# A change to a kernel

A Trainium2 kernel in Tile for eight cores. Each change is traced through the code before it is run; then its result is given, and at the end why.

## The inputs

From the reference program:

~~~python
kernel_name = 'mk_macaron_d1_jaxref_r8_73753b'
_drawn_inputs = setup_float32
def setup_float32(seed: int=0):
    np.random.seed(seed)
    _w = jnp.asarray
    def _L0_attn_setup():
        import jax, jax.numpy as jnp
        import numpy as np
        D_MODEL = 128
        N_HEADS = 16
        HEAD_DIM = D_MODEL // N_HEADS
        def alibi_slopes(n_heads):
            base = 2.0 ** (-8.0 / n_heads)
            return jnp.asarray([base ** i for i in range(1, n_heads + 1)], dtype=jnp.float32)
        key = jax.random.key(0)
        kx, kq, kk, kv, ko = jax.random.split(key, 5)
        B, T = (2, 256)
        scale = 0.02
        x = jax.random.normal(kx, (B, T, D_MODEL), dtype=jnp.float32)
        Wq = jax.random.normal(kq, (D_MODEL, D_MODEL), dtype=jnp.float32) * scale
        Wk = jax.random.normal(kk, (D_MODEL, D_MODEL), dtype=jnp.float32) * scale
        Wv = jax.random.normal(kv, (D_MODEL, D_MODEL), dtype=jnp.float32) * scale
        Wo = jax.random.normal(ko, (D_MODEL, D_MODEL), dtype=jnp.float32) * scale
        return {'x': x, 'Wq': Wq, 'Wk': Wk, 'Wv': Wv, 'Wo': Wo}
    _L0_attn_in = _L0_attn_setup()
    def _L0_ffn_setup():
        import jax, jax.numpy as jnp
        import numpy as np
        B, S, D, E, F = (2, 256, 128, 8, 512)
        key = jax.random.key(0)
        ks = jax.random.split(key, 4)
        return {'hidden_states': jax.random.normal(ks[0], (B, S, D), dtype=jnp.float32), 'Wr': jax.random.normal(ks[1], (D, E), dtype=jnp.float32) * (1.0 / np.sqrt(D)), 'W1': jax.random.normal(ks[2], (E, D, F), dtype=jnp.float32) * (1.0 / np.sqrt(D)), 'b1': jnp.zeros((E, F), dtype=jnp.float32), 'W2': jax.random.normal(ks[3], (E, F, D), dtype=jnp.float32) * (1.0 / np.sqrt(F)), 'b2': jnp.zeros((E, D), dtype=jnp.float32)}
    _L0_ffn_in = _L0_ffn_setup()
    _d = {'L0_attn_x': _L0_attn_in['x'], 'L0_attn_Wq': _L0_attn_in['Wq'], 'L0_attn_Wk': _L0_attn_in['Wk'], 'L0_attn_Wv': _L0_attn_in['Wv'], 'L0_attn_Wo': _L0_attn_in['Wo'], 'L0_ffn_Wr': _L0_ffn_in['Wr'], 'L0_ffn_W1': _L0_ffn_in['W1'], 'L0_ffn_b1': _L0_ffn_in['b1'], 'L0_ffn_W2': _L0_ffn_in['W2'], 'L0_ffn_b2': _L0_ffn_in['b2']}
    _x0 = _d['L0_attn_x']
    _d['L0_attn_x'] = jax.random.normal(jax.random.fold_in(jax.random.key(0), 1), (16, 256, 128), dtype=_x0.dtype)
    del _x0
    return _d
def setup_float32(seed=0):
    import zlib
    import numpy as np
    out = dict(_drawn_inputs(seed))
    spreads = {'L0_ffn_b1': (0.0, 0.292), 'L0_ffn_b2': (0.0, 0.1)}
    factors = {'L0_attn_Wq': 8.0, 'L0_attn_Wk': 8.0, 'L0_attn_Wv': 3.007, 'L0_attn_Wo': 3.046}
    for name, (base, spread) in spreads.items():
        noise = np.random.default_rng([zlib.crc32(name.encode()), seed]).standard_normal(out[name].shape)
        drawn = base * np.exp(spread * noise) if base else spread * noise
        out[name] = jnp.asarray(drawn.astype(out[name].dtype))
    for name, factor in factors.items():
        out[name] = (out[name] * factor).astype(out[name].dtype)
    return out
def setup_inputs():
    return {k: jnp.asarray(v).astype(jnp.bfloat16) for k, v in setup_float32(0).items()}
~~~

## The kernel

This version passes the check below.

~~~python
import numpy as np
import ml_dtypes
from concourse import mybir
from concourse.libnrt import PhysicalAddress
from concourse.replica_groups import get_dma_mask_from_physical, logical_to_physical_core_id
F32 = mybir.dt.float32
F16 = mybir.dt.float16
BF = mybir.dt.bfloat16
ALU = mybir.AluOpType
ACT = mybir.ActivationFunctionType
AX = mybir.AxisListType
SHARD = (("core_a", "core_b", "hbm"), None, None)
D, E, F, H, T, C = 128, 8, 512, 16, 256, 64
EPS = 1e-5
SCALE = 8.0 ** -0.5
CAP = 64.0
def input_shard_spec():
    return {"L0_attn_x": SHARD}
def make_tables():
    p = np.arange(128)
    t = {}
    slots = np.broadcast_to(np.arange(512, dtype=np.float32), (128, 512))
    ones = np.ones((128, 128), np.float32)
    e8 = np.zeros((128, 512), np.float32)
    for e in range(E):
        e8[e, e * C:(e + 1) * C] = 1.0
    ec = np.zeros((128, 16), np.float32)
    ec[0] = np.tile(np.arange(E) * C, 2)
    upper = (p[:, None] < p[None, :]).astype(np.float32)
    desc = np.arange(E, 0, -1, dtype=np.float32)[None, :].repeat(128, 0)
    t["hbf"] = np.concatenate([np.eye(128), upper, ones, ec, desc], axis=1).astype(ml_dtypes.bfloat16)
    t["h16"] = np.concatenate([slots, e8, np.eye(128)], axis=1).astype(np.float16)
    t["f32"] = np.concatenate([np.eye(128), np.full((128, 128), -SCALE / 2)], axis=1).astype(np.float32)
    pos = np.arange(T)
    feat = np.zeros((18, T), np.float32)
    feat[0] = 1.0
    feat[1] = pos
    for m in range(16):
        feat[2 + m] = pos // 16 == m
    aq = np.zeros((18, 4, 128), np.float32)
    ak = np.zeros((18, 4, 128), np.float32)
    for h in range(H):
        g, j = divmod(h, 4)
        s = (2.0 ** (-8.0 / H)) ** (h + 1) / SCALE
        hi = float(np.float16(s))
        lo = float(np.float16(s - hi))
        r = 32 * j + 8
        aq[0, g, r], aq[0, g, r + 1], aq[1, g, r + 2], aq[1, g, r + 3] = hi, lo, -1.0, -1.0
        ak[1, g, r], ak[1, g, r + 1], ak[0, g, r + 2], ak[0, g, r + 3] = 1.0, 1.0, hi, lo
        for half in range(2):
            for m in range(8):
                aq[2 + 8 * half + m, g, r + 4 + 8 * half + m] = 1.0
                ak[2 + 8 * half + m + 1:2 + 8 * half + 8, g, r + 4 + 8 * half + m] = -30000.0
    t["qc"] = np.einsum("fgm,ft->mgt", aq, feat).astype(np.float16)
    t["kc"] = np.einsum("fgm,ft->mgt", ak, feat).astype(np.float16)
    t["cf"] = np.concatenate([feat, ak.reshape(18, 512)], axis=1).astype(np.float16)
    return t
def kernel(tc, ins, outs):
    nc = tc.nc
    x, out = ins["L0_attn_x"], outs[0]
    tab = {k: nc.inline_tensor(v, name="tab_" + k) for k, v in make_tables().items()}
    from contextlib import ExitStack
    with ExitStack() as es:
        cst = es.enter_context(tc.sbuf_pool(name="cst", bufs=1))
        wkp = es.enter_context(tc.sbuf_pool(name="wk", bufs=1))
        pbig = es.enter_context(tc.psum_pool(name="pbig", bufs=2))
        psm = es.enter_context(tc.psum_pool(name="psm", bufs=1))
        class Wk:
            def __init__(self, b):
                self.b = b
            def tile(self, shape, dt, name, **kw):
                return wkp.tile(shape, dt, name=f"{name}_{self.b}", **kw)
        def big():
            return pbig.tile([128, 2, 512], F32, name="big")
        def bank(kind, b, shape, dt=F32):
            return psm.tile(shape, dt, name=f"{kind}{b}")
        zero = cst.tile([128, 256], BF, name="zero")
        nc.vector.memset(zero[:], 0.0)
        xin = cst.tile([128, 2, 2, D], BF, name="xin")
        nc.sync.dma_start(out=xin[:].rearrange("p b t d -> p b (t d)"), in_=x.rearrange("b (p t) d -> p b (t d)", p=128))
        hbf = cst.tile([128, 408], BF, name="hbf")
        nc.sync.dma_start(out=hbf[:], in_=tab["hbf"][:])
        wr = cst.tile([128, E], BF, name="wr")
        nc.scalar.dma_start(out=wr[:], in_=ins["L0_ffn_Wr"][:, :])
        h16 = cst.tile([128, 1152], F16, name="h16")
        nc.scalar.dma_start(out=h16[:], in_=tab["h16"][:])
        b1f = cst.tile([128, F], BF, name="b1f")
        b2f = cst.tile([128, D], BF, name="b2f")
        nc.vector.memset(b1f[:], 0.0)
        nc.vector.memset(b2f[:], 0.0)
        nc.sync.dma_start(out=b1f[0:E, :], in_=ins["L0_ffn_b1"][:, :])
        w1 = cst.tile([128, E, F], BF, name="w1")
        w2 = cst.tile([128, E, 4, D], BF, name="w2")
        for k in range(2):
            s = slice(4 * k, 4 * k + 4)
            nc.sync.dma_start(out=w1[:, s, :], in_=ins["L0_ffn_W1"][s].rearrange("e d f -> d e f"))
        nc.sync.dma_start(out=b2f[0:E, :], in_=ins["L0_ffn_b2"][:, :])
        for k in range(2):
            s = slice(4 * k, 4 * k + 4)
            nc.sync.dma_start(out=w2[:, s].rearrange("p e c d -> p e (c d)"), in_=ins["L0_ffn_W2"][s].rearrange("e (p c) d -> p e (c d)", p=128))
        watt = cst.tile([128, 4, D], BF, name="watt")
        for i, n in enumerate(("Wq", "Wk", "Wv", "Wo")):
            nc.sync.dma_start(out=watt[:, i], in_=ins["L0_attn_" + n][:, :])
        cf = cst.tile([18, T + 512], F16, name="cf")
        nc.sync.dma_start(out=cf[:], in_=tab["cf"][:])
        f32t = cst.tile([128, 256], F32, name="f32t")
        nc.sync.dma_start(out=f32t[:], in_=tab["f32"][:])
        qkc = [cst.tile([128, 4, T], F16, name=f"qkc{i}") for i in range(2)]
        for i in range(2):
            nc.sync.dma_start(out=qkc[i][:], in_=tab["qk"[i] + "c"][:])
        identbf, upper, onesbf = hbf[:, 0:128], hbf[:, 128:256], hbf[:, 256:384]
        ec, desc = hbf[:, 384:400], hbf[:, 400:408]
        slots, e8, id16 = h16[:, 0:512], h16[:, 512:1024], h16[:, 1024:1152]
        ident32, bnd = f32t[:, 0:128], f32t[:, 128:256]
        feat = cf[:, 0:T]
        acon = cf[:, T:].rearrange("r (g m) -> r g m", g=4)
        neghalf = cst.tile([128, 2], F32, name="neghalf")
        nc.gpsimd.memset(neghalf[:], -0.5)
        warm = cst.tile([128, 1], F32, name="warm")
        nc.gpsimd.memset(warm[:], 0.0)
        nc.scalar.activation(warm[:], warm[:], ACT.Gelu)
        wrf = cst.tile([128, E], F32, name="wrf")
        wrc = cst.tile([128, E], F32, name="wrc")
        wrh = cst.tile([128, E], BF, name="wrh")
        wrl = cst.tile([128, E], BF, name="wrl")
        ones32 = cst.tile([128, 128], F32, name="ones32")
        nc.gpsimd.memset(ones32[:], 1.0 / D)
        nc.vector.tensor_copy(wrf[:], wr[:])
        cm = bank("s", 1, [128, E])
        nc.tensor.matmul(cm[:], lhsT=ones32[:], rhs=wrf[:], start=True, stop=True)
        nc.vector.tensor_tensor(wrc[:], wrf[:], cm[:], ALU.subtract)
        nc.vector.tensor_copy(wrh[:], wrc[:])
        nc.vector.tensor_tensor(wrl[:], wrc[:], wrh[:], ALU.subtract)
        st = [dict(wk=Wk(b)) for b in range(2)]
        def norm_stats(b, src):
            wk = st[b]["wk"]
            bst = wk.tile([128, 2, 6], F32, name="bst")
            mv = wk.tile([128, 2, 2], F32, name="mv")
            for t in range(2):
                nc.vector.bn_stats(bst[:, t], src[:, t])
                nc.vector.bn_aggr(mv[:, t], bst[:, t])
            rstd = wk.tile([128, 2], F32, name="rstd")
            ve = wk.tile([128, 2], F32, name="ve")
            nc.vector.tensor_scalar(ve[:], mv[:, :, 1], EPS, None, ALU.add)
            nc.gpsimd.tensor_tensor(rstd[:], ve[:], neghalf[:], ALU.pow)
            xn = wk.tile([128, 2, D], F16, name="xn")
            for t in range(2):
                nc.vector.tensor_scalar(xn[:, t], src[:, t], mv[:, t, 0:1], rstd[:, t:t + 1], ALU.subtract, ALU.mult)
            return rstd, xn
        def f_logits(b, src, first):
            z_ = st[b]
            wk = z_["wk"]
            xtp = bank("m", b, [128, 2, 128], BF if first else F32)
            xt = wk.tile([128, 2, 128], BF if first else F32, name="xtb" if first else "xtf")
            for t in range(2):
                nc.tensor.transpose(xtp[:, t], src[:, t], identbf if first else ident32)
            nc.vector.tensor_copy(xt[:], xtp[:])
            yield
            sm = bank("s", b, [128, 5, E])
            lg = sm[:, 0:2]
            for t in range(2):
                if first:
                    nc.tensor.matmul(lg[:, t], lhsT=xt[:, t], rhs=wrh[:], start=True, stop=False)
                    nc.tensor.matmul(lg[:, t], lhsT=xt[:, t], rhs=wrl[:], start=False, stop=True)
                else:
                    nc.tensor.matmul(lg[:, t], lhsT=xt[:, t], rhs=wrc[:], start=True, stop=True)
            mx = wk.tile([128, 2], F32, name="mx")
            nc.vector.tensor_reduce(mx[:], lg[:], AX.X, ALU.max)
            tie = wk.tile([128, 2, E], F32, name="tie")
            for t in range(2):
                nc.vector.scalar_tensor_tensor(tie[:, t], lg[:, t], mx[:, t:t + 1], desc, ALU.is_equal, ALU.mult)
            tm = wk.tile([128, 2], F32, name="tm")
            nc.vector.tensor_reduce(tm[:], tie[:], AX.X, ALU.max)
            oh = wk.tile([128, 2, E], BF, name="oh")
            nc.vector.tensor_tensor(oh[:], tie[:], tm[:].unsqueeze(2).broadcast_to([128, 2, E]), ALU.is_equal)
            z_.update(sm=sm, lg=lg, mx=mx, oh=oh)
            yield
        def f_slots(b, src):
            z_ = st[b]
            wk, oh = z_["wk"], z_["oh"]
            rk = z_["sm"][:, 2:4]
            rkf = rk.rearrange("p t e -> p (t e)")
            nc.tensor.matmul(rkf, lhsT=onesbf[0:1, :], rhs=ec[0:1, :], start=True, stop=False)
            nc.tensor.matmul(rkf, lhsT=upper, rhs=oh[:].rearrange("p t e -> p (t e)"), start=False, stop=False)
            nc.tensor.matmul(rk[:, 1], lhsT=onesbf, rhs=oh[:, 0], start=False, stop=True)
            sel = wk.tile([128, 2, E], F32, name="sel")
            slot = wk.tile([128, 2], F32, name="slot")
            nc.vector.tensor_tensor(sel[:], rk[:], oh[:], ALU.mult)
            nc.vector.tensor_reduce(slot[:], sel[:], AX.X, ALU.add)
            gat = wk.tile([128, 2, 512], F16, name="gat")
            for t in range(2):
                nc.vector.tensor_scalar(gat[:, t], slots, slot[:, t:t + 1], None, ALU.is_equal)
            z_["gat"] = gat
        def f_norm(b, src):
            st[b]["rstd"], st[b]["xn"] = norm_stats(b, src)
        def f_gather(b):
            z_ = st[b]
            xgp = bank("m", b, [128, 512])
            for t in range(2):
                nc.tensor.matmul(xgp[:], lhsT=z_["xn"][:, t], rhs=z_["gat"][:, t], start=(t == 0), stop=(t == 1))
            xg = z_["wk"].tile([128, 512], F16, name="xg")
            nc.scalar.activation(xg[:], xgp[:], ACT.Copy)
            z_["xg"] = xg
        def f_weight(b):
            z_ = st[b]
            wk = z_["wk"]
            z = wk.tile([128, 2, E], F32, name="z")
            nc.vector.tensor_tensor(z[:], z_["lg"][:], z_["mx"][:].unsqueeze(2).broadcast_to([128, 2, E]), ALU.subtract)
            th = wk.tile([128, 2, E], F32, name="th")
            nc.vector.tensor_tensor(z[:], z[:], z_["rstd"][:].unsqueeze(2).broadcast_to([128, 2, E]), ALU.mult)
            nc.scalar.activation(th[:], z[:], ACT.Tanh, scale=0.5)
            den = wk.tile([128, 2, E], F32, name="den")
            se = wk.tile([128, 2], F32, name="se")
            wgt = wk.tile([128, 2], F32, name="wgt")
            nc.vector.tensor_scalar(den[:], th[:], -0.5, 0.5, ALU.mult, ALU.add)
            nc.vector.reciprocal(den[:], den[:])
            nc.vector.scalar_tensor_tensor(th[:].rearrange("p t e -> p (t e)"), th[:].rearrange("p t e -> p (t e)"), 1.0, den[:].rearrange("p t e -> p (t e)"), ALU.add, ALU.mult)
            nc.vector.tensor_reduce(se[:], th[:], AX.X, ALU.add)
            nc.vector.reciprocal(wgt[:], se[:])
            z_["wgt"] = wgt
        def f_back(b):
            z_ = st[b]
            gtp = bank("s", b, [128, 4, 2, 128], F16)
            gt = z_["wk"].tile([128, 4, 256], F16, name="gt")
            for k in range(4):
                for t in range(2):
                    nc.tensor.transpose(gtp[:, k, t], z_["gat"][:, t, k * 128:(k + 1) * 128], id16)
            for k in range(2):
                nc.vector.tensor_copy(gt[:, 2 * k:2 * k + 2], gtp[:, 2 * k:2 * k + 2].rearrange("p k t n -> p k (t n)"))
            z_["gt"] = gt
        def keep_warm(pre, n):
            for _ in range(n):
                nc.tensor.matmul(pre[:, 0, 0:256], lhsT=zero[:, 0:128], rhs=zero[:], start=True, stop=True)
        def f_bias1(b, pr, pre=None):
            pre = pre or big()
            for i in range(2):
                nc.tensor.matmul(pre[:, i], lhsT=b1f[:, 2 * pr + i::4], rhs=e8, start=True, stop=False)
            st[b]["pre"] = st[b].get("pre", {})
            st[b]["pre"][pr] = pre
        def f_up(b, pr):
            z_ = st[b]
            if pr == 0:
                z_["hid"] = z_["wk"].tile([128, 4, 512], BF, name="hid")
            pre = z_["pre"][pr]
            for i in range(2):
                c = 2 * pr + i
                for e in range(E):
                    s = slice(e * C, (e + 1) * C)
                    nc.tensor.matmul(pre[:, i, s], lhsT=w1[:, e, c::4], rhs=z_["xg"][:, s], start=False, stop=(e == E - 1))
            nc.scalar.activation(z_["hid"][:, 2 * pr:2 * pr + 2, :], pre[:], ACT.Gelu)
        def f_down(b, pr, act=False):
            z_ = st[b]
            if pr == 0:
                z_["yp"] = bank("m", b, [128, 4, D])
                for k in range(4):
                    nc.tensor.matmul(z_["yp"][:, k], lhsT=e8[:, k * 128:(k + 1) * 128], rhs=b2f[:], start=(k == 0), stop=False)
            yp = z_["yp"]
            for k in range(4):
                for c in (2 * pr, 2 * pr + 1):
                    for i in range(2):
                        e = 2 * k + i
                        nc.tensor.matmul(yp[64 * i:64 * i + 64, k], lhsT=z_["hid"][:, c, e * C:(e + 1) * C], rhs=w2[:, e, c], start=False, stop=(c == 3 and k == 3))
            if pr == 1:
                z_["y"] = z_["wk"].tile([128, 4, D], BF, name="y")
                if act:
                    nc.scalar.activation(z_["y"][:], yp[:], ACT.Copy)
                else:
                    nc.vector.tensor_copy(z_["y"][:], yp[:])
        def f_scatter(b, src, dst):
            z_ = st[b]
            op = bank("s", b, [128, 2, D])
            for t in range(2):
                for k in range(4):
                    nc.tensor.matmul(op[:, t], lhsT=z_["gt"][:, k, t * 128:(t + 1) * 128], rhs=z_["y"][:, k], start=(k == 0), stop=(k == 3))
            for t in range(2):
                nc.vector.scalar_tensor_tensor(dst[:, t], op[:, t], z_["wgt"][:, t:t + 1], src[:, t], ALU.mult, ALU.add)
        def load_exp(b):
            nc.scalar.activation(warm[:], st[b]["hid"][:, 3, 511:512], ACT.Exp, scale=0.0)
        def load_gelu(b):
            nc.scalar.activation(warm[:], st[b]["pt"][7][:, 1, 2, 127:128], ACT.Gelu, scale=0.0)
        wqk = cst.tile([128, 2, 4, 4, 32], F16, name="wqk")
        wvo = cst.tile([128, 2, D], BF, name="wvo")
        vaug = [cst.tile([128, 2, H, 9], BF, name=f"vaug{b}") for b in range(2)]
        nc.gpsimd.memset(wqk[:], 0.0)
        for b in range(2):
            nc.gpsimd.memset(vaug[b][:], 1.0)
        def a_prep():
            wtp = bank("s", 1, [128, 4, D], BF)
            for i in range(4):
                nc.tensor.transpose(wtp[:, i], watt[:, i], identbf)
            for i in range(2):
                nc.vector.tensor_copy(wqk[:, i, :, :, 0:8], wtp[:, i].rearrange("p (g j r) -> p g j r", g=4, j=4))
            nc.vector.tensor_copy(wvo[:], wtp[:, 2:4])
        def a_norm(b, src):
            z_ = st[b]
            wk = z_["wk"]
            _, xn = norm_stats(b, src)
            xtp = bank("s", b, [128, 2, 128], F16)
            for t in range(2):
                nc.tensor.transpose(xtp[:, t], xn[:, t], id16)
            xt = wk.tile([128, T], F16, name="xta")
            nc.vector.tensor_copy(xt[:].rearrange("d (p t) -> d t p", t=2), xtp[:])
            z_["xt"] = xt
        def a_const(b):
            z_ = st[b]
            z_["qkp"] = [pbig.tile([128, 4, T], F32, name="big") for i in range(2)]
            for g in range(4):
                nc.tensor.matmul(z_["qkp"][1][:, g], lhsT=acon[:, g], rhs=feat, start=(g % 2 == 0), stop=False)
            for _ in range(7):
                nc.tensor.matmul(z_["qkp"][0][:, 0], lhsT=zero[:, 0:128], rhs=zero[:], start=True, stop=True)
        def a_proj(b):
            z_ = st[b]
            wk, xt = z_["wk"], z_["xt"]
            nat = bank("m", b, [128, 2, 2, H, 8])
            for kt in range(2):
                nc.tensor.matmul(nat[:, kt], lhsT=xt[:, kt * 128:(kt + 1) * 128], rhs=wqk[:, :, :, :, 0:8].rearrange("p i g j r -> p i (g j) r"), start=True, stop=True)
            sq = wk.tile([128, 2, 2, H, 8], F32, name="sq")
            nc.scalar.activation(sq[:], nat[:], ACT.Square)
            n2 = wk.tile([128, 2, 2, H], F32, name="n2")
            nm = wk.tile([128, 2], F32, name="nm")
            nc.vector.tensor_reduce(n2[:], sq[:], AX.X, ALU.add)
            nc.vector.tensor_reduce(nm[:], n2[:].rearrange("p k i h -> p i k h"), AX.XY, ALU.max)
            z_["qk"] = [wk.tile([128, 4, T], F16, name=f"qk{i}") for i in range(2)]
            for hf in range(2):
                gs = slice(2 * hf, 2 * hf + 2)
                for i in range(2):
                    pp = z_["qkp"][i]
                    for g in range(2 * hf, 2 * hf + 2):
                        nc.tensor.matmul(pp[:, g], lhsT=wqk[:, i, g].rearrange("p j r -> p (j r)"), rhs=xt[:], start=(i == 0), stop=(i == 0 or g % 2 == 1))
                    if i == 0:
                        nc.vector.tensor_tensor(z_["qk"][i][:, gs], pp[:, gs], qkc[i][:, gs], ALU.add)
                    else:
                        nc.scalar.activation(z_["qk"][i][:, gs], pp[:, gs], ACT.Copy)
            vp = bank("s", b, [128, 2, D])
            for kt in range(2):
                nc.tensor.matmul(vp[:, kt], lhsT=xt[:, kt * 128:(kt + 1) * 128], rhs=wvo[:, 0], start=True, stop=True)
            nc.scalar.activation(vaug[b][:, :, :, 0:8], vp[:].rearrange("p k (h r) -> p k h r", h=H), ACT.Copy)
            z_["nm"] = nm
        def a_proj_late(b):
            z_ = st[b]
            wk, xt = z_["wk"], z_["xt"]
            nat = bank("m", b, [128, 2, 2, H, 8])
            for kt in range(2):
                nc.tensor.matmul(nat[:, kt], lhsT=xt[:, kt * 128:(kt + 1) * 128], rhs=wqk[:, :, :, :, 0:8].rearrange("p i g j r -> p i (g j) r"), start=True, stop=True)
            vp = bank("s", b, [128, 2, D])
            for kt in range(2):
                nc.tensor.matmul(vp[:, kt], lhsT=xt[:, kt * 128:(kt + 1) * 128], rhs=wvo[:, 0], start=True, stop=True)
            sq = wk.tile([128, 2, 2, H, 8], F32, name="sq")
            n2 = wk.tile([128, 2, 2, H], F32, name="n2")
            nm = wk.tile([128, 2], F32, name="nm")
            nc.scalar.activation(sq[:], nat[:], ACT.Square)
            nc.vector.tensor_copy(vaug[b][:, :, :, 0:8], vp[:].rearrange("p k (h r) -> p k h r", h=H))
            nc.vector.tensor_reduce(n2[:], sq[:], AX.X, ALU.add)
            nc.vector.tensor_reduce(nm[:], n2[:].rearrange("p k i h -> p i k h"), AX.XY, ALU.max)
            z_["nm"] = nm
            z_["qk"] = [wk.tile([128, 4, T], F16, name=f"qk{i}") for i in range(2)]
            yield
            for hf in range(2):
                gs = slice(2 * hf, 2 * hf + 2)
                for i in range(2):
                    pp = bank("ms"[i], b, [128, 2, T])
                    for g in range(2):
                        nc.tensor.matmul(pp[:, g], lhsT=wqk[:, i, 2 * hf + g].rearrange("p j r -> p (j r)"), rhs=xt[:], start=True, stop=True)
                    nc.vector.tensor_tensor(z_["qk"][i][:, gs], pp[:], qkc[i][:, gs], ALU.add)
                    yield
        def a_shift(b):
            z_ = st[b]
            wk = z_["wk"]
            nt = bank("s", b, [128, 160])
            nc.tensor.matmul(nt[0:2, 0:128], lhsT=z_["nm"][:], rhs=ident32, start=True, stop=True)
            n1 = wk.tile([2, 1], F32, name="n1")
            nc.vector.tensor_reduce(n1[:], nt[0:2, 0:128], AX.X, ALU.max)
            yield
            nc.tensor.matmul(nt[:, 128:129], lhsT=bnd[0:2, :], rhs=n1[:], start=True, stop=True)
            sh = wk.tile([128, 1], F32, name="sh")
            nc.vector.tensor_scalar(sh[:], nt[:, 128:129], CAP, 0.0, ALU.add, ALU.min)
            z_["sh"] = sh
            yield
        def a_scores(b, n):
            z_ = st[b]
            (q, k), sh = z_["qk"], z_["sh"]
            if n == 0:
                z_["o"] = bank("m", b, [128, 2, H, 9])
                z_["pt"] = {}
            g, jj = divmod(n, 2)
            sc = big()
            for i in range(2):
                r = 32 * (2 * jj + i)
                nc.tensor.matmul(sc[:, i, 0:256], lhsT=k[r:r + 32, g, 0:128], rhs=q[r:r + 32, g, :], start=True, stop=True)
            for i in range(2):
                r = 32 * (2 * jj + i)
                nc.tensor.matmul(sc[:, i, 256:384], lhsT=k[r:r + 32, g, 128:256], rhs=q[r:r + 32, g, 128:256], start=True, stop=True)
            pt = z_["wk"].tile([128, 2, 3, 128], BF, name="pt", bufs=4)
            nc.scalar.activation(pt[:].rearrange("p i k c -> p i (k c)"), sc[:, :, 0:384], ACT.Exp, scale=SCALE, bias=sh[:])
            nc.gpsimd.affine_select(out=pt[:, :, 0::2, :], in_=pt[:, :, 0::2, :], pattern=[[0, 2], [0, 2], [1, 128]], compare_op=ALU.is_ge, fill=0.0, base=0, channel_multiplier=-1)
            z_["pt"][n] = pt
        def a_values(b, n):
            z_ = st[b]
            o, pt = z_["o"], z_["pt"][n]
            for i in range(2):
                h = 2 * n + i
                nc.tensor.matmul(o[:, 0, h], lhsT=pt[:, i, 0], rhs=vaug[b][:, 0, h], start=True, stop=True)
                nc.tensor.matmul(o[:, 1, h], lhsT=pt[:, i, 1], rhs=vaug[b][:, 0, h], start=True, stop=False)
                nc.tensor.matmul(o[:, 1, h], lhsT=pt[:, i, 2], rhs=vaug[b][:, 1, h], start=False, stop=True)
        def a_out(b, src, dst):
            z_ = st[b]
            wk, o = z_["wk"], z_["o"]
            rec = wk.tile([128, 2, H], F32, name="rec")
            nc.vector.tensor_scalar(rec[:], o[:, :, :, 8], 1e-30, None, ALU.max)
            nc.vector.reciprocal(rec[:], rec[:])
            ao = wk.tile([128, 2, H, 8], BF, name="ao")
            for t in range(2):
                nc.vector.tensor_tensor(ao[:, t], o[:, t, :, 0:8], rec[:, t].unsqueeze(2).broadcast_to([128, H, 8]), ALU.mult)
            yield
            atp = bank("s", b, [128, 2, 128], BF)
            for t in range(2):
                nc.tensor.transpose(atp[:, t], ao[:, t].rearrange("p h r -> p (h r)"), identbf)
            at = wk.tile([128, T], BF, name="at")
            nc.vector.tensor_copy(at[:], atp[:].rearrange("p t k -> p (t k)"))
            yield
            rp = bank("s", b, [128, 2, D])
            for t in range(2):
                nc.tensor.matmul(rp[:, t], lhsT=at[:, t::2], rhs=wvo[:, 1], start=True, stop=True)
            nc.vector.tensor_tensor(dst[:], rp[:], src[:], ALU.add)
            yield
        x2 = [cst.tile([128, 2, D], F32, name=f"x2_{b}") for b in range(2)]
        x3 = [cst.tile([128, 2, D], F32, name=f"x3_{b}") for b in range(2)]
        yo = [cst.tile([128, 2, D], BF, name=f"yo_{b}") for b in range(2)]
        every = [cst.tile([128, 7, 2, D], BF, name=f"every_{b}") for b in range(2)]
        x1 = [xin[:, b] for b in range(2)]
        with tc.manual_schedule(engines={mybir.EngineType.PE}):
            pre0 = big()
            keep_warm(pre0, 10)
            l0, l1 = f_logits(0, x1[0], True), f_logits(1, x1[1], True)
            next(l0), next(l1)
            keep_warm(pre0, 2)
            next(l0), next(l1)
            keep_warm(pre0, 3)
            f_norm(0, x1[0])
            f_slots(0, x1[0])
            keep_warm(pre0, 2)
            f_slots(1, x1[1])
            f_norm(1, x1[1])
            keep_warm(pre0, 2)
            f_bias1(0, 0, pre0)
            f_bias1(0, 1)
            f_gather(0)
            f_gather(1)
            f_up(0, 0)
            f_up(0, 1)
            f_weight(0)
            f_weight(1)
            f_back(0)
            f_bias1(1, 0)
            f_up(1, 0)
            f_bias1(1, 1)
            f_up(1, 1)
            load_exp(1)
            f_down(0, 0)
            f_down(0, 1)
            f_back(1)
            f_down(1, 0)
            f_scatter(0, x1[0], x2[0])
            f_down(1, 1, True)
            a_prep()
            f_scatter(1, x1[1], x2[1])
            a_const(0)
            a_norm(0, x2[0])
            a_proj(0)
            a_norm(1, x2[1])
            s0, s1 = a_shift(0), a_shift(1)
            next(s0)
            p1 = a_proj_late(1)
            next(p1)
            next(s0)
            a_scores(0, 0)
            a_scores(0, 1)
            next(p1)
            for n in range(2, 8):
                a_scores(0, n)
                a_values(0, n - 2)
                if n < 5:
                    next(p1)
                elif n == 6:
                    next(s1)
                elif n == 7:
                    next(s1)
            o0 = a_out(0, x2[0], x3[0])
            l0 = f_logits(0, x3[0], False)
            a_scores(1, 0)
            a_values(0, 6)
            a_scores(1, 1)
            a_values(0, 7)
            next(o0)
            a_scores(1, 2)
            a_values(1, 0)
            next(o0)
            a_scores(1, 3)
            a_values(1, 1)
            next(o0)
            a_scores(1, 4)
            a_values(1, 2)
            next(l0)
            a_scores(1, 5)
            a_values(1, 3)
            next(l0)
            f_norm(0, x3[0])
            a_scores(1, 6)
            a_values(1, 4)
            f_slots(0, x3[0])
            a_scores(1, 7)
            a_values(1, 5)
            a_values(1, 6)
            f_gather(0)
            f_bias1(0, 0)
            f_bias1(0, 1)
            a_values(1, 7)
            load_gelu(1)
            f_up(0, 0)
            o1 = a_out(1, x2[1], x3[1])
            next(o1), next(o1)
            f_up(0, 1)
            next(o1)
            l1 = f_logits(1, x3[1], False)
            f_back(0)
            next(l1)
            f_down(0, 0)
            next(l1)
            f_weight(0)
            f_norm(1, x3[1])
            f_bias1(1, 0)
            f_slots(1, x3[1])
            f_bias1(1, 1)
            f_down(0, 1)
            f_gather(1)
            f_back(1)
            f_weight(1)
            f_up(1, 0)
            f_up(1, 1)
            f_scatter(0, x3[0], yo[0])
            f_down(1, 0)
            f_down(1, 1)
            f_scatter(1, x3[1], yo[1])
        ov = out.rearrange("(r b) (p t) d -> p r b (t d)", r=8, p=128)
        def mask_to0(logical):
            return get_dma_mask_from_physical(logical_to_physical_core_id(logical, 0), logical_to_physical_core_id(logical - logical % 8, 0))
        with tc.collective(replica_groups=[list(range(8))], shared_outs=[e[:] for e in every], sems=2) as cc:
            for arm in tc.SwitchCoreId([mybir.EngineType.Pool, mybir.EngineType.SP], n=128):
                rank = arm.logical % 8
                r0 = arm.logical - rank
                if rank == 0:
                    cc.wait_entry_barrier(synchronizes=[e[:] for e in every])
                    n = sum(bin(mask_to0(r0 + r)).count("1") for r in range(1, 8))
                    for b in range(2):
                        cc.wait_inc(cc.sems[b], n, acquire=[every[b][:]])
                    for b in range(2):
                        nc.sync.dma_start(out=ov[:, 0, b], in_=yo[b][:].rearrange("p t d -> p (t d)"))
                        nc.sync.dma_start(out=ov[:, 1:8, b], in_=every[b][:].rearrange("p r t d -> p r (t d)"))
                else:
                    pa = PhysicalAddress.from_phys(logical_to_physical_core_id(r0, 0), node_id=arm.pa.node_id)
                    for b in range(2):
                        cc.remote_dma(every[b][:, rank - 1], yo[b][:], remote_sem=cc.sems[b], pid=pa.pnc, routing_id=pa.rid, dma_engine_mask=mask_to0(arm.logical))
~~~

## The check

Each version is built for the chip and then run in the instruction-level simulator with its race detector on. The run must end, and the outputs must be finite and agree with the reference within bounds. A version can fail by a data race, a semaphore race, a deadlock, NaN or inf, wrong values, a read of memory that it has not written, or a refusal by the build. The simulator fills memory that was never written with NaN and refuses most reads of bytes that still belong to an earlier tile. Tile gives a tile its slot at its first write; tiles of one tag take their slots in the order in which the code first writes them, while other ready work may be reordered; a deadlock over slots is found when the kernel is built.

## Change 1, to the kernel above

~~~diff
--- before.py
+++ after.py
@@ -5,6 +5,7 @@
 from concourse.replica_groups import get_dma_mask_from_physical, logical_to_physical_core_id
 F32 = mybir.dt.float32
 F16 = mybir.dt.float16
+I32 = mybir.dt.int32
 BF = mybir.dt.bfloat16
 ALU = mybir.AluOpType
 ACT = mybir.ActivationFunctionType
@@ -13,6 +14,7 @@
 D, E, F, H, T, C = 128, 8, 512, 16, 256, 64
 EPS = 1e-5
 SCALE = 8.0 ** -0.5
+DMIN = 1e-30
 CAP = 64.0
 def input_shard_spec():
     return {"L0_attn_x": SHARD}
@@ -132,6 +134,7 @@
         nc.vector.tensor_copy(wrh[:], wrc[:])
         nc.vector.tensor_tensor(wrl[:], wrc[:], wrh[:], ALU.subtract)
         st = [dict(wk=Wk(b)) for b in range(2)]
+        flags = cst.tile([128, 6], F32, name="flags")
         def norm_stats(b, src):
             wk = st[b]["wk"]
             bst = wk.tile([128, 2, 6], F32, name="bst")
@@ -193,6 +196,13 @@
             z_["gat"] = gat
         def f_norm(b, src):
             st[b]["rstd"], st[b]["xn"] = norm_stats(b, src)
+        def f_count(b, first):
+            z_ = st[b]
+            cnt = z_["sm"][:, 4]
+            for t in range(2):
+                nc.tensor.matmul(cnt, lhsT=onesbf, rhs=z_["oh"][:, t], start=(t == 0), stop=(t == 1))
+            i = b if first else 2 + b
+            nc.vector.tensor_reduce(flags[:, i:i + 1], cnt, AX.X, ALU.max)
         def f_gather(b):
             z_ = st[b]
             xgp = bank("m", b, [128, 512])
@@ -274,6 +284,16 @@
                     nc.tensor.matmul(op[:, t], lhsT=z_["gt"][:, k, t * 128:(t + 1) * 128], rhs=z_["y"][:, k], start=(k == 0), stop=(k == 3))
             for t in range(2):
                 nc.vector.scalar_tensor_tensor(dst[:, t], op[:, t], z_["wgt"][:, t:t + 1], src[:, t], ALU.mult, ALU.add)
+        def f_verdict():
+            over = cst.tile([128, 6], BF, name="over")
+            nc.vector.tensor_scalar(over[:], flags[:], 1.0, None, ALU.is_gt)
+            vd = st[1]["sm"][0:1, 4, 0:6]
+            nc.tensor.matmul(vd, lhsT=onesbf[:, 0:1], rhs=over[:], start=True, stop=True)
+            bad = cst.tile([1, 1], F32, name="bad")
+            badi = cst.tile([1, 1], I32, name="badi")
+            nc.vector.tensor_reduce(bad[:], vd, AX.X, ALU.add)
+            nc.vector.tensor_copy(badi[:], bad[:])
+            return badi
         def load_exp(b):
             nc.scalar.activation(warm[:], st[b]["hid"][:, 3, 511:512], ACT.Exp, scale=0.0)
         def load_gelu(b):
@@ -406,8 +426,11 @@
             z_ = st[b]
             wk, o = z_["wk"], z_["o"]
             rec = wk.tile([128, 2, H], F32, name="rec")
-            nc.vector.tensor_scalar(rec[:], o[:, :, :, 8], 1e-30, None, ALU.max)
+            z_["rmax"] = wk.tile([128, 2, H], F32, name="rmax")
+            nc.vector.tensor_scalar(rec[:], o[:, :, :, 8], DMIN, None, ALU.max)
             nc.vector.reciprocal(rec[:], rec[:])
+            nc.vector.tensor_scalar(z_["rmax"][:], rec[:], (C + 1) * DMIN, None, ALU.mult)
+            nc.vector.tensor_reduce(flags[:, 4 + b:5 + b], z_["rmax"][:], AX.XY, ALU.max)
             ao = wk.tile([128, 2, H, 8], BF, name="ao")
             for t in range(2):
                 nc.vector.tensor_tensor(ao[:, t], o[:, t, :, 0:8], rec[:, t].unsqueeze(2).broadcast_to([128, H, 8]), ALU.mult)
@@ -440,6 +463,8 @@
             f_slots(0, x1[0])
             keep_warm(pre0, 2)
             f_slots(1, x1[1])
+            f_count(0, True)
+            f_count(1, True)
             f_norm(1, x1[1])
             keep_warm(pre0, 2)
             f_bias1(0, 0, pre0)
@@ -508,6 +533,7 @@
             a_scores(1, 6)
             a_values(1, 4)
             f_slots(0, x3[0])
+            f_count(0, False)
             a_scores(1, 7)
             a_values(1, 5)
             a_values(1, 6)
@@ -530,9 +556,11 @@
             f_norm(1, x3[1])
             f_bias1(1, 0)
             f_slots(1, x3[1])
+            f_count(1, False)
             f_bias1(1, 1)
             f_down(0, 1)
             f_gather(1)
+            bad = f_verdict()
             f_back(1)
             f_weight(1)
             f_up(1, 0)
@@ -541,6 +569,107 @@
             f_down(1, 0)
             f_down(1, 1)
             f_scatter(1, x3[1], yo[1])
+        def exact_experts(b, src, dst):
+            wk = st[b]["wk"]
+            xf = wk.tile([128, 2, D], F32, name="xf")
+            nc.vector.tensor_copy(xf[:], src)
+            rstd, xn = norm_stats(b, xf)
+            xtp = big()
+            xt = wk.tile([128, 2, 128], F32, name="xtf")
+            for t in range(2):
+                nc.tensor.transpose(xtp[:, 0, t * 128:(t + 1) * 128], xf[:, t], ident32)
+            nc.vector.tensor_copy(xt[:].rearrange("p t k -> p (t k)"), xtp[:, 0, 0:256])
+            sm = bank("s", b, [128, 5, E])
+            for t in range(2):
+                nc.tensor.matmul(sm[:, t], lhsT=xt[:, t], rhs=wrc[:], start=True, stop=True)
+            lg = wk.tile([128, 2, E], F32, name="elg")
+            nc.vector.tensor_copy(lg[:], sm[:, 0:2])
+            mx = wk.tile([128, 2], F32, name="mx")
+            nc.vector.tensor_reduce(mx[:], lg[:], AX.X, ALU.max)
+            tie = wk.tile([128, 2, E], F32, name="tie")
+            for t in range(2):
+                nc.vector.scalar_tensor_tensor(tie[:, t], lg[:, t], mx[:, t:t + 1], desc, ALU.is_equal, ALU.mult)
+            tm = wk.tile([128, 2], F32, name="tm")
+            nc.vector.tensor_reduce(tm[:], tie[:], AX.X, ALU.max)
+            oh = wk.tile([128, 2, E], F32, name="eoh")
+            nc.vector.tensor_tensor(oh[:], tie[:], tm[:].unsqueeze(2).broadcast_to([128, 2, E]), ALU.is_equal)
+            st[b].update(lg=lg, mx=mx, rstd=rstd)
+            f_weight(b)
+            mw = wk.tile([128, 2, E], F32, name="mw")
+            mh = wk.tile([128, 2, E], F16, name="mh")
+            nc.vector.tensor_tensor(mw[:], oh[:], st[b]["wgt"][:].unsqueeze(2).broadcast_to([128, 2, E]), ALU.mult)
+            nc.vector.tensor_copy(mh[:], mw[:])
+            ntp = bank("s", b, [128, 2, 128], F16)
+            nt = wk.tile([128, 2, 128], F16, name="nt")
+            for t in range(2):
+                nc.tensor.transpose(ntp[:, t], xn[:, t], id16)
+            nc.vector.tensor_copy(nt[:], ntp[:])
+            mtp = bank("s", b, [E, 2, 128], F16)
+            mt = wk.tile([E, 2, 128], F16, name="mt")
+            for t in range(2):
+                nc.tensor.transpose(mtp[:, t], mh[:, t], id16)
+            nc.vector.tensor_copy(mt[:], mtp[:])
+            acc = wk.tile([128, 2, D], F32, name="acc")
+            bp = bank("m", b, [128, 2, D])
+            for t in range(2):
+                nc.tensor.matmul(bp[:, t], lhsT=mt[:, t], rhs=b2f[0:E, :], start=True, stop=True)
+            nc.vector.tensor_tensor(acc[:], bp[:], xf[:], ALU.add)
+            for e in range(E):
+                pre = big()
+                row = e8[:, e * C:(e + 1) * C].unsqueeze(1).broadcast_to([128, 4, C])
+                for c in range(4):
+                    o_ = pre[:, c // 2, (c % 2) * 256:(c % 2) * 256 + 256]
+                    nc.tensor.matmul(o_, lhsT=b1f[:, c::4], rhs=row, start=True, stop=False)
+                    nc.tensor.matmul(o_, lhsT=w1[:, e, c::4], rhs=nt[:].rearrange("p t k -> p (t k)"), start=False, stop=True)
+                hid = wk.tile([128, 4, 256], BF, name="ehid")
+                nc.scalar.activation(hid[:].rearrange("p (i c) k -> p i (c k)", i=2), pre[:], ACT.Gelu)
+                yp = bank("m", b, [128, 2, D])
+                for t in range(2):
+                    for c in range(4):
+                        nc.tensor.matmul(yp[:, t], lhsT=hid[:, c, t * 128:(t + 1) * 128], rhs=w2[:, e, c], start=(c == 0), stop=(c == 3))
+                for t in range(2):
+                    nc.vector.scalar_tensor_tensor(acc[:, t], yp[:, t], mw[:, t, e:e + 1], acc[:, t], ALU.mult, ALU.add)
+            nc.vector.tensor_copy(dst[:], acc[:])
+        def exact_attention(b, src, dst):
+            z_ = st[b]
+            wk = z_["wk"]
+            a_norm(b, src)
+            for _ in a_proj_late(b):
+                pass
+            q, k = z_["qk"]
+            o = bank("m", b, [128, 2, H, 9])
+            for h in range(H):
+                g, j = divmod(h, 4)
+                r = 32 * j
+                for t in range(2):
+                    n = 128 * (t + 1)
+                    sc = big()
+                    nc.tensor.matmul(sc[:, 0, 0:n], lhsT=q[r:r + 32, g, t * 128:(t + 1) * 128], rhs=k[r:r + 32, g, 0:n], start=True, stop=True)
+                    es_ = wk.tile([128, 256], F32, name="es")
+                    nc.vector.tensor_copy(es_[:, 0:n], sc[:, 0, 0:n])
+                    nc.gpsimd.affine_select(out=es_[:, n - 128:n], in_=es_[:, n - 128:n], pattern=[[-1, 128]], compare_op=ALU.is_ge, fill=-1e30, base=0, channel_multiplier=1)
+                    em = wk.tile([128, 1], F32, name="em")
+                    nc.vector.tensor_reduce(em[:], es_[:, 0:n], AX.X, ALU.max)
+                    nc.vector.tensor_scalar(em[:], em[:], -SCALE, None, ALU.mult)
+                    ep = wk.tile([128, 256], BF, name="ep")
+                    nc.scalar.activation(ep[:, 0:n], es_[:, 0:n], ACT.Exp, scale=SCALE, bias=em[:])
+                    tp = bank("s", b, [128, 2, 128], BF)
+                    et = wk.tile([128, 2, 128], BF, name="et")
+                    for u in range(t + 1):
+                        nc.tensor.transpose(tp[:, u], ep[:, u * 128:(u + 1) * 128], identbf)
+                    nc.vector.tensor_copy(et[:, 0:t + 1], tp[:, 0:t + 1])
+                    for u in range(t + 1):
+                        nc.tensor.matmul(o[:, t, h], lhsT=et[:, u], rhs=vaug[b][:, u, h], start=(u == 0), stop=(u == t))
+            z_["o"] = o
+            for _ in a_out(b, src, dst):
+                pass
+        ENG = [mybir.EngineType.PE, mybir.EngineType.Activation, mybir.EngineType.DVE, mybir.EngineType.Pool]
+        n_bad = nc.values_load(bad[0:1, 0:1], engines=ENG, min_val=0, max_val=1024)
+        with tc.If(n_bad > 0):
+            for b in range(2):
+                exact_experts(b, x1[b], x2[b])
+                exact_attention(b, x2[b], x3[b])
+                exact_experts(b, x3[b][:], yo[b])
         ov = out.rearrange("(r b) (p t) d -> p r b (t d)", r=8, p=128)
         def mask_to0(logical):
             return get_dma_mask_from_physical(logical_to_physical_core_id(logical, 0), logical_to_physical_core_id(logical - logical % 8, 0))
~~~

### Trace

1. Hunks in order.
   - `I32` and `DMIN` are new constants.
   - `flags` is a new `cst` tile [128,6] F32.
   - `f_count` writes `sm[:, 4]` in bank s0 or s1, and one column of `flags`.
   - `f_verdict` writes `over`, `vd` (bank s1, row 4), `bad` and `badi`.
   - `a_out` gains `rmax` and writes `flags` column 4+b.
   - Four `f_count` calls and one `f_verdict` call enter the PE-ordered block.
   - `exact_experts` and `exact_attention` use tag `big`, banks m/s and new work tiles.
   - `values_load` on four engines and `tc.If(n_bad > 0)` guard them.

2. Are all six columns of `flags` written before `over` reads them? `f_count(0,True)` and `f_count(1,True)` write 0 and 1. `f_count(0,False)` and `f_count(1,False)` write 2 and 3. The first `next` of `o0` and of `o1` writes 4 and 5. `f_verdict` follows all of them, so every byte has a writer.

3. Does `f_count` harm the s bank? Its `start=True` clears has_written bits over the bank. The Trainium skill's PSUM page states that only bits are cleared and the data remains. The `lg` and `rk` groups are closed by then, so later reads of `lg` and `rk` see their values. Row 4 exists in `[128, 5, E]`. The two matmuls (t=0 start, t=1 stop) sum 256 one-hot rows into token counts.

4. Is `st[1]["sm"]` still live at `f_verdict`? Its next s1 tile comes from `f_back(1)`, one line later. `vd` is [1,6] inside eight columns, with `lhsT=onesbf[:, 0:1]` and `rhs=over`, both [128,..] bf16. The PE queue waits there for `over`, which needs DVE work fed only by earlier PE instructions. `f_back(1)` then waits for `bad` and for the DVE read in `f_weight(1)`, neither of which needs a later PE instruction. No cycle forms.

5. What value does `bad` take? `over` is `flags[:] > 1.0`. Columns 0 to 3 hold raw maxima: 256 tokens over 8 experts give at least 32. So those four columns are always 1 on 128 partitions, and the sum is at least 512. Columns 4 and 5 add at most 256, giving at most 768, inside `max_val=1024`. The scaling `(C + 1) * DMIN` fits a threshold of 64, so 1.0 makes the branch always run. That costs time; the outputs now rest on the exact path.

6. `exact_experts`, routing. `xf` is a float32 copy of the source, `norm_stats` gives `rstd` and `xn`, and the float32 transposes go to 256 columns of one `big` bank. `sm[:, t]` uses `wrc`, as in the non-first branch of `f_logits`. `elg` copies rows 0:2, both written. `f_weight` finds `lg`, `mx` and `rstd` under those names through `st[b].update`. `mw` is one-hot times the weight.

7. `exact_experts`, bias and layout. `mh[:, t]` [128,8] transposes to `mtp[:, t]` [8,128], and `mt` multiplies `b2f[0:E, :]` over 8 partitions. `acc` becomes the weighted bias plus `xf`. For e=0, c=0, `row` is 64 columns repeated 4 times, 256 in all, with ones only on partition 0, so the bias is `b1[0, 4f]`. `w1[:, e, c::4]` yields hidden unit 4f+c, and `w2` was loaded with `(p c)`, so partition f, index c is row 4f+c. For e=7, `e8` columns 448:512 select partition 7.

8. Output and moving shapes: `o_` is [128,256] while `row` is [128,4,64]. The element counts agree and the free pattern is two-dimensional. Whether the builder compares shapes rather than sizes is not shown in the printed lines, so this is a residual doubt.

9. Could the c=1 bias matmul, ready before `nt`, be issued between the c=0 bias and its product and clear c=0's bits? Both write the same bank of one tile, and Tile keeps queue order between TensorE instructions on one bank. The order stays bias0, product0, bias1, product1; the later clear finds c=0 finished. c=2 and c=3 repeat this in the second bank.

10. The Gelu reads [128,2,512] and writes `ehid` as `(i c) k`, so c//2 and c%2 match. `yp[:, t]` runs c=0..3 as one group, then the other t. Each t adds `yp*mw` to `acc`: one PSUM input, one SBUF input, one [P,1] scalar. The middle trip, e=4, reuses the m bank after the accumulation read, and `big` has two slots. After e=7 `acc` is cast or copied to `x2` or `yo`.

11. `exact_attention`. `a_norm` makes `xta` in natural token order; `a_proj_late` is exhausted, so all four group quarters of `q` and `k` and all of `vaug` are written. At h=0, t=0: K=32 at partition 0, n=128. At h=7: g=1, r=96. At h=15, t=1: n=256, r=96. All start on 32-row boundaries.

12. Masking: queries lie on partitions. The `affine_select` value is p−y, with y over the last 128 keys, so keys y≤p stay and the rest become −1e30. For t=1 the first 128 keys are all visible; the table's −30000 terms act only inside one half. The row maximum includes the diagonal, so `exp` has arguments at most about 0 and the denominator is about 1 or more. No inf or NaN follows.

13. Do partial tiles expose unwritten bytes? At t=0, `es` and `ep` are written and read on 0:128, and `tp` and `et` on 0:1. At t=1 both full ranges are written. `o[:, t, h]` accumulates u=0 then u=1. The next group needs a new `et`, whose single slot frees only after u=1, so no `start` falls inside an open group. `a_out` then reads every (t,h).

14. Slots: `o` takes bank m after the last `pp` on m is read; `tp`, `atp` and `rp` take s in turn. `big` is never held beyond its copy. New SBUF is roughly 8 KiB per b, small beside 208 KiB; PSUM stays at 4+4 banks.

15. Legality: Pool's `affine_select` works on SBUF, no DMA is inside the branch, and its four engines are the four in `ENG`. `badi` is one int32 in SBUF. `yo` is rewritten before the DMAs that follow in code order; Tile orders these. The internals of `values_load` and `tc.If` are not printed.

16. Weighing: the always-true threshold is an efficiency flaw, and the path it forces computes the same function without capacity loss. The riskiest new access is the repeated-start accumulation in `pre`, closed by same-bank queue order. The matmul with unequal dimension counts and the conditional's build remain the doubts. The forecast is that the version should pass; a build refusal is the nearest alternative.

Verdict before the run: it passes the check (chance of passing: 69 in 100).

### Result

The version passed the check.

## Why change 1 passed

A near version deadlocked:

~~~text
concourse.bass_interp.DeadlockException: Deadlock detected!
Tile s1_1127 (needed by I-1129, InstMatmult from kernel.py::237) is waiting for a slot of tag 's1' (without tag= or offset=, a tile's tag is its name) of pool 'psm' (bufs=1); all of that tag's slots are held by s1_1047.
If the tiles on a line above must be live at the same time, raise bufs= for their tag or give some of them another tag.
Core 0, ins I-1130, InstMatmult from kernel.py::237 deadlocked waiting for instruction I-1129, InstMatmult from kernel.py::237 to start in instruction I-1130
[cut]
~~~

From that version to this one:

~~~diff
--- before.py
+++ after.py
@@ -287,5 +287,5 @@
         def f_verdict():
             over = cst.tile([128, 6], BF, name="over")
-            nc.vector.tensor_scalar(over[:], flags[:], float(C), None, ALU.is_gt)
+            nc.vector.tensor_scalar(over[:], flags[:], 1.0, None, ALU.is_gt)
             vd = st[1]["sm"][0:1, 4, 0:6]
             nc.tensor.matmul(vd, lhsT=onesbf[:, 0:1], rhs=over[:], start=True, stop=True)
@@ -561,7 +561,7 @@
             f_down(0, 1)
             f_gather(1)
+            bad = f_verdict()
             f_back(1)
             f_weight(1)
-            bad = f_verdict()
             f_up(1, 0)
             f_up(1, 1)
~~~

The place most likely to break is the late use of `st[1]["sm"]`. `f_verdict` writes `vd = st[1]["sm"][0:1, 4, 0:6]`, and the reduce into `bad` reads it. Tag `s1` has one slot (`psm`, `bufs=1`), and inside `tc.manual_schedule` the PE order is the order of the code.

In the near version `bad = f_verdict()` followed `f_back(1)`. The message says `s1_1127`, needed by I-1129, waits for a slot held by `s1_1047`, and I-1130 waits for I-1129. The message names no function, but line 237, counted in the changed kernel, is the `nc.tensor.transpose` line of `f_back`. With tag `s1`, I-1129 and I-1130 are therefore transposes of `f_back(1)` into `gtp`, and `s1_1047` is the `s1` tile before it, the `sm` tile that the later `f_verdict` still uses. The slot frees only after the verdict's matmul and reduce, but that matmul stood behind the transposes on PE: a cycle.

Here `bad = f_verdict()` precedes `f_back(1)`. Its matmul waits only for `over`, whose six `flags` columns come from earlier work. `f_weight(1)` also reads `sm`, through `lg`, after `f_back(1)` in the code, but on DVE, not fixed behind those transposes.

The deciding rule comes from the code and the message: under a fixed PE order, every use on PE of a single-slot tile must precede the first PE write of the next tile of that tag. The threshold change does not enter the cycle; it makes the exact branch always run.

On a chip. No chip run of this version is shown, and a pass in the simulator leaves that open.

The trace in hindsight. Step 4 decided it: the next `s1` tile "comes from `f_back(1)`, one line later", and the verdict needs only earlier PE work. Recounts hold: a maximum of at least 32 in each of four columns over 128 partitions gives 512, up to 768 with the other two; new work tiles total 7,524 bytes per b before padding, near the stated 8 KiB. Step 16 ranks the `pre` accumulation as riskiest, while the near version's run shows the risk was the place of `f_verdict`. The pass settles step 8's doubt over unequal dimension counts and step 15's over building `values_load` and `tc.If`, which rested on unprinted internals. Because the branch always runs, the pass does not test this version's fast-path values, which the branch overwrites, or an untaken branch.

To carry over. When a late read or write is added to a PSUM tile of a one-slot tag under a fixed PE order, check that its last PE use stands before the first PE write of the next tile of that tag.
